# A change to a kernel

A Trainium2 kernel in raw Bass. Each change is traced through the code before it is run; then its result is given, and at the end why.

## The inputs

From the reference program:

~~~python
kernel_name = 'mk_recurrent_d2_jaxref_r8_5e4010'
~~~

The reference program's inputs, by name, type and shape:

~~~text
L0_attn_inputs: float32 [8, 1024, 128]
L0_attn_ln1_scale: float32 [128]
L0_attn_ln1_bias: float32 [128]
L0_attn_Wq: float32 [128, 16, 8]
L0_attn_bq: float32 [16, 8]
L0_attn_Wk: float32 [128, 16, 8]
L0_attn_bk: float32 [16, 8]
L0_attn_Wv: float32 [128, 16, 8]
L0_attn_bv: float32 [16, 8]
L0_attn_Wo: float32 [16, 8, 128]
L0_attn_bo: float32 [128]
L0_attn_ln2_scale: float32 [128]
L0_attn_ln2_bias: float32 [128]
L0_attn_W1: float32 [128, 512]
L0_attn_b1: float32 [512]
L0_attn_W2: float32 [512, 128]
L0_attn_b2: float32 [128]
L0_ffn_ln_gamma: float32 [128]
L0_ffn_ln_beta: float32 [128]
L0_ffn_abel_w: float32 [128, 128]
L0_ffn_abel_b: float32 [128]
L0_ffn_moe_gate_w: float32 [128, 8]
L0_ffn_moe_gate_b: float32 [8]
L0_ffn_ew1: float32 [8, 128, 256]
L0_ffn_eb1: float32 [8, 256]
L0_ffn_ew2: float32 [8, 256, 128]
L0_ffn_eb2: float32 [8, 128]
L0_ffn_gens: float32 [3, 128, 128]
L0_ffn_gc_w: float32 [256, 1]
L0_ffn_gc_b: float32 [1]
L1_attn_nu_log: float32 [32]
L1_attn_theta_log: float32 [32]
L1_attn_B_re: float32 [32, 128]
L1_attn_B_im: float32 [32, 128]
L1_attn_C_re: float32 [128, 32]
L1_attn_C_im: float32 [128, 32]
L1_attn_D_mat: float32 [128, 128]
L1_attn_W1: float32 [128, 512]
L1_attn_W2: float32 [512, 128]
L1_attn_res_logit: float32 []
L1_ffn_gate_w: float32 [128, 8]
L1_ffn_gate_b: float32 [8]
L1_ffn_rw1: float32 [8, 128, 256]
L1_ffn_rb1: float32 [8, 256]
L1_ffn_rw2: float32 [8, 128, 256]
L1_ffn_rb2: float32 [8, 256]
L1_ffn_rw3: float32 [8, 256, 128]
L1_ffn_rb3: float32 [8, 128]
L1_ffn_sw1: float32 [2, 128, 256]
L1_ffn_sb1: float32 [2, 256]
L1_ffn_sw2: float32 [2, 128, 256]
L1_ffn_sb2: float32 [2, 256]
L1_ffn_sw3: float32 [2, 256, 128]
L1_ffn_sb3: float32 [2, 128]
~~~

## The kernel

This version passes the check below. Parts that the changes do not touch are left out, as marked.

~~~python
from contextlib import ExitStack
import numpy as np
import concourse.bass as bass
from concourse import mybir
F32 = mybir.dt.float32
F32R = mybir.dt.float32r
I32 = mybir.dt.int32
ALU = mybir.AluOpType
ACT = mybir.ActivationFunctionType
AX = mybir.AxisListType
P = 128
B, S, D = 8, 1024, 128
T = S // P
C = 512
NC = S // C
TC = C // P
E = 8
NS = 2
HC = 2
MC = 4
KEPS = 0.001
N_STATE = 32
MAGIC = 12582912.0
HALF_PI_TURNS = 0.25
HIDDEN = []
for _c in range(NC):
    HIDDEN += [("E0", _c, e, k) for e in range(E) for k in range(HC)]
    HIDDEN += [("M0", _c, 0, k) for k in range(MC)]
for _c in range(NC):
    HIDDEN += [("E1", _c, e, k) for e in (*range(E, E + NS), *range(E)) for k in range(HC)]
    HIDDEN += [("M1", _c, 0, k) for k in range(MC)]
NH = len(HIDDEN)
RING = 6
SPLIT_RING = 4
LAG = 4
HOOKS = {
    0: ["TN.0"], 1: ["DEN.0"], 2: ["DEH.0"], 4: ["NUM.0"], 5: ["TN.1"], 6: ["O.0"], 7: ["LN2.0"], 8: ["DEN.1"], 9: ["DEH.1"], 10: ["NUM.1"],
    11: ["O.1"], 12: ["LN2.1", "AB.0"], 13: ["TX.0"], 14: ["TY.0"], 15: ["TX.1"], 17: ["AB.1"],
    19: ["EV.0"], 20: ["ROT.0"], 21: ["GT.0"], 22: ["MIX.0"], 23: ["SA.0"], 27: ["PA.0"], 29: ["TP.0"], 30: ["LN3.0"],
    31: ["TY.1"], 34: ["T3.0"], 35: ["GLB.0"], 37: ["RY.0"], 38: ["RZ.0"],
    39: ["EV.1"], 40: ["ROT.1"], 41: ["GT.1"], 42: ["WTB.0", "MIX.1"], 43: ["SA.1"], 46: ["PA.1"], 48: ["TP.1"],
    49: ["LN3.1", "BU.0"], 50: ["FO.0"], 52: ["Y.0", "NL.0"], 53: ["T3.1", "NL.1"], 54: ["GLB.1", "YS.0"], 55: ["RY.1"],
    56: ["RZ.1", "NZ.0"], 57: ["BU.1", "ZA.0"], 58: ["FO.1"], 60: ["Y.1"], 61: ["WTB.1"], 63: ["G1.0"], 64: ["S1.0"],
    65: ["YS.1"], 67: ["SB.0", "TF.0"], 68: ["PB.0", "FS.0"], 69: ["TF.1"], 70: ["TQ.0", "GA.0"], 71: ["TA.0"],
    72: ["TA.1"], 73: ["KV.0"], 74: ["RX.0"], 75: ["KV.1"], 76: ["RX.1"], 77: ["KV.2"], 79: ["KV.3"], 81: ["WT.0"],
    84: ["Q.0"], 87: ["G1.1"], 88: ["WT.1", "S1.1", "FS.1"], 91: ["SB.1", "PB.1", "KVA.0"], 92: ["TQ.1", "Q.1"],
}
NSLOT = max(max(HOOKS) + 1, NH + LAG)
STAGES = [_s for _j in sorted(HOOKS) for _s in HOOKS[_j]]
EARLY = [_s for _s in STAGES if _s.split(".")[0] in ("NL", "NZ", "ZA", "TA", "TF", "FS", "GA", "RX", "WT", "KV", "KVA", "Q")]
NEXT = [_s for _s in EARLY if _s.split(".")[0] not in ("NL", "NZ", "ZA", "FS", "RX")]
MISC = [_s for _s in STAGES if _s not in EARLY and _s.split(".")[0] not in
        ("LN2", "EV", "MIX", "SA", "PA", "LN3", "RY", "RZ", "DEH", "YS", "G1", "S1", "SB", "PB")]
BANKED = [_s for _s in STAGES if _s in NEXT or _s in MISC]
def up_uses(j):
    return 2 if HIDDEN[j][0] == "E1" else 1
UP_OF = [sum(up_uses(k) for k in range(j)) for j in range(NH)]
NUP = UP_OF[-1] + up_uses(NH - 1)
PRODUCTS = [sum(HIDDEN[k][0][0] == "E" and HIDDEN[k][2] < E for k in range(j + 1)) for j in range(NH)]
NPROD = PRODUCTS[-1]
SPLITS = [sum(HIDDEN[k][0][0] == "M" for k in range(j + 1)) for j in range(NH)]
NSPLIT = SPLITS[-1]
WB_OF, n_wb = {}, 0
for kind, c, e, k in HIDDEN:
    if kind[0] == "E" and e < E and k == 0:
        WB_OF[kind, c, e] = n_wb
        n_wb += 1
ACC = []
for kind, c, e, k in HIDDEN:
    if (kind, c) not in ACC:
        ACC.append((kind, c))
LAST = {kc: max(j for j in range(NH) if HIDDEN[j][:2] == kc) for kc in ACC}
FIRST = {kc: min(j for j in range(NH) if HIDDEN[j][:2] == kc) for kc in ACC}
VECS = {}
_n = 0
for _name, _w in (("ln1s", 1), ("ln1b", 1), ("gam", 1), ("bet", 1), ("ln2s", 1), ("ln2b", 1), ("bq", 1), ("b2", 1),
                  ("abb", 1), ("b1", MC), ("eb1", E * HC), ("rb1", E * HC), ("rb2", E * HC), ("sb1", NS * HC),
                  ("sb2", NS * HC), ("sb3", NS), ("nu", 1), ("theta", 1), ("gcb", 1), ("res", 1)):
    VECS[_name] = _n
    _n += _w
NVEC = _n
ROWS = {"bkv": 0, "gb0": 256, "gb1": 264, "bo": 272}
NROW = 400
W0 = {"ab": 0, "w1": 1, "w2": 1 + MC, "e1": 1 + 2 * MC}
NW0 = 1 + 2 * MC + E * HC
W1 = {"w1": NW0, "w2": NW0 + MC, "u1": NW0 + 2 * MC, "u2": NW0 + 2 * MC + (E + NS) * HC}
NW = NW0 + 2 * MC + 2 * (E + NS) * HC
DOWN = {"E0": 0, "E1": E * HC}
NDOWN = (2 * E + NS) * HC
MATS = ["wkv", "wkv_", "wq", "wo", "gca", "gcm", "bin", "cin", "dm"]
NMAT = len(MATS)
CONST = {"ident": (0, 128), "mask": (128, 128), "fold": (256, 128), "tie": (384, 64), "turn": (448, 1),
         "csign": (449, 1), "isign": (450, 1)}
NCONST = 451
# ... lines 95 to 110 left out
EXPM_TERMS = 9
EXPM_SQUARINGS = 4
EXPM_STEPS = EXPM_TERMS + EXPM_SQUARINGS + 2
N_VECTOR_STEPS, N_VECTOR_EARLY = 24, 11
N_POOL_STEPS, N_POOL_EARLY = 20, 13
class Count:
    def __init__(self, sem, per, start=0):
        self.s, self.per, self.start = sem, per, start
    def at(self, i, k):
        i, ahead = i if isinstance(i, tuple) else (i, 0)
        return i * self.per + (self.start + ahead * self.per + k)
EXP_C = [1.9875691500E-4, 1.3981999507E-3, 8.3334519073E-3, 4.1665795894E-2, 1.6666665459E-1, 5.0000001201E-1]
def parts_of_inverse_two_pi(n):
    two_pi = 2 * 314159265358979323846264338327950288419716939937510582097494
    x = (10 ** 59 << 200) // two_pi
    out = []
    for _ in range(n):
        drop = x.bit_length() - 12
        part = (x >> drop) << drop
        out.append(float(part) * 2.0 ** -200)
        x -= part
    return out
def fused_kernel(nc, x, wpack, wdown, mats, vecs, rows, gates, ebias, gens, consts, sel, steps, out):
    with ExitStack() as ctx:
        def sb(name, shape, dt=F32):
            return ctx.enter_context(nc.sbuf_tensor(name, shape, dt))
        def sem(name, per=0, start=0):
            return Count(ctx.enter_context(nc.semaphore(name)), per, start)
# ... lines 139 to 190 left out
        def flat(t):
            return t[:].rearrange("p a b -> p (a b)")
        def col(name, k=0):
            return vec[:, VECS[name] + k:VECS[name] + k + 1]
        ps = [ctx.enter_context(nc.psum_tensor(f"bank{n}", [P, C], F32)) for n in range(8)]
        acc_bank, wb_bank, up_bank, misc_bank = ps[0], (ps[1], ps[7]), ps[2:6], ps[6]
        ld_down = sem("ld_down")
        ld_con = sem("ld_con")
# ... lines 199 to 207 left out
        up_read = [sem(f"up_read{b}", NUP // 4) for b in range(4)]
        misc_full, misc_read = sem("misc_full", len(MISC)), sem("misc_read", len(MISC), 1)
        next_full, next_read = sem("next_full", len(NEXT)), sem("next_read", len(NEXT))
        acc_read = sem("acc_read", len(ACC))
# ... lines 212 to 226 left out
        logits_ready, exp_ready = sem("logits_ready", NC), sem("exp_ready", NC)
        v_ready = sem("v_ready", NC)
        y_hi, y_lo, g1_ready, p1_ready = sem("y_hi", NC), sem("y_lo", NC), sem("g1_ready", NC), sem("p1_ready", NC)
        NSTAGE = (NW + 7) // 8
        stage = [flat(hid)[:, h * 1024:(h + 1) * 1024].rearrange("p (m n) -> p m n", n=P) for h in range(2)]
        sel_f = flat(hid)[0:2 * E, 2048:3072]
        steps_, turns, turns_ = flat(x_tm), kv[:, 0:S], kv[:, S:2 * S]
        gen = flat(aT)[:, 0:6 * P].rearrange("p (k n) -> p k n", n=P)
        xp = flat(abT).rearrange("p (k n) -> p k n", n=P)
        xv = x.rearrange("b (t p) d -> b p t d", p=P)
        ov = out.rearrange("b (t p) d -> b p t d", p=P)
        def read_out(eng, i, name):
            order, read = (NEXT, next_read) if name in NEXT else (MISC, misc_read)
            eng.wait_ge(read.s, read.at(i, order.index(name) + 1))
        def slice_complete(eng, i, j):
            kind, c, e, k = HIDDEN[j]
            n = UP_OF[j] + up_uses(j) - 1
            if kind[0] == "E" and e < E:
                eng.wait_ge(hid_prod.s, hid_prod.at(i, PRODUCTS[j]))
            else:
                eng.wait_ge(up_read[n % 4].s, up_read[n % 4].at(i, n // 4 + 1))
        def acc_in(eng, i, kind, c):
            eng.wait_ge(hid_used.s, hid_used.at(i, LAST[kind, c] + 1))
        def acc_out(eng, i, kind, c):
            eng.wait_ge(acc_read.s, acc_read.at(i, ACC.index((kind, c)) + 1))
        def bank_of(eng, i, name):
            if name in NEXT:
                eng.wait_ge(next_full.s, next_full.at(i, NEXT.index(name) + 1))
                return misc_bank, next_read.s
            eng.wait_ge(misc_full.s, misc_full.at(i, MISC.index(name) + 1))
            return misc_bank, misc_read.s
        def mlp_input(kind, c):
            return (ghi[:], glo[:]) if kind[0] == "M" else (fhi[:, c, :], flo[:, c, :])
        block = ctx.enter_context(nc.Block())
        @block.sync
        def _(sp):
            sp.dma_start(zn[:], xv[0]).then_inc(z_loaded.s, 16)
            loads = ((con[:], consts), (vec[:], vecs), (row[:], rows), (gate[:], gates), (eb[:], ebias), (mat[:], mats),
                     (gen, gens), (steps_, steps), (sel_f, sel))
            for dst, src in loads:
                sp.dma_start(dst, src).then_inc(ld_con.s, 16)
            for g in range(NSTAGE):
                n = min(8, NW - 8 * g)
                if g >= 2:
                    sp.wait_ge(stage_used.s, g - 1)
                sp.dma_start(stage[g % 2][:, 0:n, :], wpack[:, 8 * g:8 * g + n, :]).then_inc(ld_w[g % 2].s, 16)
            sp.dma_start(down[:], wdown).then_inc(ld_down.s, 16)
            sp.wait_ge(setup_done.s, 2)
            sp.dma_start(x_tm[:], xv[0]).then_inc(x_loaded.s, 16)
            def store(i):
                for c in range(NC):
                    read_out(sp, i, f"TQ.{c}")
                    sp.dma_start(ov[i][:, c * TC:(c + 1) * TC, :], x_tm[:, c * TC:(c + 1) * TC, :]).then_inc(stored.s, 16)
            with sp.Fori(0, B - 1) as i:
                sp.wait_ge(misc_full.s, misc_full.at(i, MISC.index("TX.1") + 1))
                sp.wait_ge(y2_ready.s, y2_ready.at(i, NC))
                sp.dma_start(zn[:], xv[i + 1]).then_inc(z_loaded.s, 16)
                store(i)
                sp.wait_ge(stored.s, stored.at(i, 16 * NC))
                sp.dma_start(x_tm[:], xv[i + 1]).then_inc(x_loaded.s, 16)
            store(B - 1)
            sp.wait_ge(stored.s, 16 * NC * B)
        @block.gpsimd
        def _(pool):
# ... lines 291 to 293 left out
            def wide(t, n):
                return t.unsqueeze(len(t.shape)).to_broadcast([*t.shape, n])
            def rsqrt(o, a):
                e = power[:]
                for _ in range(len(a.shape) - 2):
                    e = e.unsqueeze(1)
                return g.tensor_tensor(o, a, e.to_broadcast(list(a.shape)), ALU.pow)
            def steps_of(sem_, i):
                done = [0]
                def do(ins):
                    done[0] += 1
                    ins.then_inc(sem_.s, 1)
                    pool.wait_ge(sem_.s, sem_.at(i, done[0]))
                return do, done
            holds = [0]
            def hold():
                k = 1 + holds[0] % 11
                holds[0] += 1
                g.tensor_tensor(pause[:, k:k + 1], power[:], power[:], ALU.add)
            def scalars(*args):
                hold()
                return g.tensor_scalar(*args)
            def scaled(dst, src, tiles, scale, sem_):
                for t in tiles:
                    last = g.tensor_scalar(dst[:, t, :], src[:, t, :], scale[:, t:t + 1], None, ALU.mult)
                last.then_inc(sem_.s, 1)
            def normalise(dst, src, tiles, m, r):
                hold()
                for t in tiles:
                    last = g.tensor_scalar(dst[:, t, :], src[:, t, :], m[:, t, 0:1], r[:, 0, t:t + 1],
                                           ALU.subtract, ALU.mult)
                return last
            def split_weights(do, c, sem_):
                hi = lw[:, c * TC:(c + 1) * TC, 0:E]
                do(scalars(hi.bitcast(F32R), wt, 1.0, 0.0, ALU.mult, ALU.add))
                g.tensor_tensor(lw[:, c * TC:(c + 1) * TC, E:2 * E], wt, hi, ALU.subtract).then_inc(sem_.s, 1)
            def early(s, n, i, do):
                base = s.split(".")[0]
                if base == "NZ":
                    var = nmv[:, :, 1]
                    pool.wait_ge(next_moments.s, next_moments.at(n, 1))
# ... lines 335 to 342 left out
                    if i is not None:
                        pool.wait_ge(misc_full.s, misc_full.at(i, MISC.index("TY.1") + 1))
                    hold()
                    scaled(zb, zn, range(T), nra[:, 1, :], zb_ready)
                elif base == "ZA":
                    if i is not None:
                        pool.wait_ge(misc_full.s, misc_full.at(i, MISC.index("T3.1") + 1))
                        hold()
                    scaled(za, zn, range(T), nra[:, 0, :], za_ready)
                elif base == "KV":
                    h = int(s[-1])
                    read_out(pool, n, s)
                    scalars(kvt[:, 2 * h:2 * h + 2, 0:P], kvt[:, 2 * h:2 * h + 2, 0:P], 0.0, KEPS, ALU.max,
                                    ALU.add).then_inc(phi_k.s, 1)
                elif base == "RX":
                    c, q = int(s[-1]), cmp1[:, 0, 0:TC, :]
                    if c == 0:
# ... lines 360 to 367 left out
            def stage_pool(s, i, do):
                base, c = s.split(".")[0], int(s[-1])
                tiles = range(c * TC, (c + 1) * TC)
                if base in ("LN2", "LN3"):
                    ready, eps, dst, src, sem_ = ((moments2, 1e-6, zb, zn, y2_ready) if base == "LN2" else
                                                  (moments3, 1e-5, za, x_tm, z3_ready))
# ... lines 374 to 393 left out
            def c_(n):
                return one[:, n:n + 1]
            def step(ins):
                count[0] += 1
                ins.then_inc(gamma_step.s, 1)
                pool.wait_ge(gamma_step.s, count[0])
                k, off = divmod(count[0] - GAMMA_FIRST, GAMMA_EVERY)
                if off == 0 and 0 <= k < len(between):
                    early(between[k], 0, None, do_first)
            def add(o, a, b):
                step(g.tensor_tensor(c_(o), c_(a), c_(b), ALU.add))
            def sub(o, a, b):
                step(g.tensor_tensor(c_(o), c_(a), c_(b), ALU.subtract))
            def mul(o, a, b):
                step(g.tensor_tensor(c_(o), c_(a), c_(b), ALU.mult))
            def lin(o, a, scale, shift=0.0):
                step(g.tensor_scalar(c_(o), c_(a), float(scale), float(shift), ALU.mult, ALU.add))
            U1, U2 = 10, 11
            def two_sum(s, e, a, b):
                add(s, a, b)
                sub(U1, s, a)
                sub(U2, s, U1)
                sub(U2, a, U2)
                sub(U1, b, U1)
                add(e, U2, U1)
            def cut(h, l, a):
                lin(U1, a, 4097.0)
                sub(l, U1, a)
                sub(h, U1, l)
                sub(l, a, h)
            def two_product(p, e, a, ah, al, b, bh, bl):
                mul(p, a, b)
                mul(U1, ah, bh)
                sub(e, U1, p)
                for x, y in ((ah, bl), (al, bh), (al, bl)):
                    mul(U1, x, y)
                    add(e, e, U1)
            def constant(o, value):
                step(g.memset(c_(o), float(value)))
            def near(value):
                hi = float(np.float32(value))
                return hi, float(value) - hi
            def top12(value):
                t = np.float32(np.float32(value) * np.float32(4097.0))
                hi = np.float32(t - np.float32(t - np.float32(value)))
                return float(hi), float(value) - float(hi)
            do_first, _ = steps_of(pool_early, 0)
            POOL_EARLY = [s for s in EARLY if s.split(".")[0] in ("NZ", "ZA", "KV", "RX")]
# ... lines 442 to 445 left out
            H, L = 7, 8
# ... lines 447 to 459 left out
            RH, RL, RA, RB = 18, 19, 20, 21
            two_sum(RH, RL, 16, 17)
            cut(RA, RB, RH)
            ZH, ZL, ZA, ZB = 22, 23, 24, 25
# ... lines 464 to 468 left out
            WH, WL, WA, WB = 26, 27, 28, 29
# ... lines 470 to 499 left out
            COS, SIN, M = 35, 36, 3
            add(COS, 17, 16)
            VH, VL, VA, VB = 37, 38, 39, 40
            two_product(VH, VL, RH, RA, RB, ZH, ZA, ZB)
            mul(12, RH, ZL)
            add(VL, VL, 12)
# ... lines 506 to 529 left out
            MX, MN, Y, Q = 41, 42, 43, 44
# ... lines 531 to 546 left out
            A, RS = 45, 46
# ... lines 548 to 569 left out
            def batch(i, more):
                do, done = steps_of(pool_step, i)
                do_early, done_early = steps_of(pool_early, (i, 1))
                for s in STAGES:
                    if s not in EARLY:
                        stage_pool(s, i, do)
                    elif more:
                        early(s, (i, 1), i, do_early)
                assert done[0] == N_POOL_STEPS and done_early[0] in (0, N_POOL_EARLY), ("pool", done, done_early)
# ... lines 579 to 581 left out
            batch(B - 1, False)
        @block.tensor
        def _(pe):
            mm, tr = nc.tensor.matmul, nc.tensor.transpose
            def expm_products(n):
                pe.wait_ge(expm_ready.s, n + 1)
                if n < EXPM_TERMS - 1:
                    for m in range(3):
                        last = mm(ps[0][:, m * P:(m + 1) * P], gen[:, 3 + m, :], xp[:, m, :], start=True, stop=True)
                elif n == EXPM_TERMS - 1:
                    for m in range(3):
                        last = tr(ps[1][:, m * P:(m + 1) * P], xp[:, m, :], ident)
                elif n < EXPM_TERMS + EXPM_SQUARINGS:
                    for m in range(3):
                        mm(ps[0][:, m * P:(m + 1) * P], xp[:, 3 + m, :], xp[:, m, :], start=True, stop=True)
                        last = mm(ps[1][:, m * P:(m + 1) * P], xp[:, m, :], xp[:, 3 + m, :], start=True, stop=True)
                elif n == EXPM_TERMS + EXPM_SQUARINGS:
                    last = mm(ps[0][:, 0:P], xp[:, 1, :], xp[:, 3, :], start=True, stop=True)
                else:
                    last = mm(ps[0][:, 0:P], xp[:, 6, :], xp[:, 2, :], start=True, stop=True)
                last.then_inc(expm_product.s, 1)
            def take(name, i):
                early_ = name in NEXT
                n = BANKED.index(name)
                if early_ and isinstance(i, int):
                    before = [s for s in BANKED[:n] if s in NEXT]
                elif not early_ and isinstance(i, int):
                    before = [s for s in BANKED[:n] if s in MISC]
                else:
                    before = BANKED[:n]
                if before:
                    s, now = before[-1], i[0] if early_ and isinstance(i, tuple) else i
                    read_out(pe, (now, 1) if s in NEXT and not isinstance(i, int) else i if s in NEXT else now, s)
                elif not early_:
                    read_out(pe, i, NEXT[-1])
                return misc_bank
            def filled(name, last):
                last.then_inc(next_full.s if name in NEXT else misc_full.s, 1)
            def transposes(name, i, src, c):
                bank = take(name, i)
                for t in range(TC):
                    last = tr(bank[:, t * P:(t + 1) * P], src[:, c * TC + t, :], ident)
                filled(name, last)
            def back(name, i, src, c):
                bank = take(name, i)
                for t in range(TC):
                    last = tr(bank[:, t * P:(t + 1) * P], src[:, c, t * P:(t + 1) * P], ident)
                filled(name, last)
            def turn_weights(name, i, c):
                bank = take(name, i)
                for t in range(TC):
                    last = tr(bank[0:2 * E, t * P:(t + 1) * P], lw[:, c * TC + t, :], ident)
                filled(name, last)
            def logits(name, i, src, tiles, layer):
                bank = take(name, i)
                for t in tiles:
                    o = t % len(tiles)
                    last = mm(bank[:, o * E:(o + 1) * E], src[:, t // TC, (t % TC) * P:(t % TC + 1) * P],
                              gate[:, layer, :], start=True, stop=True)
                filled(name, last)
            def three(bank, w, parts, start, stop):
                hi, lo = parts
                mm(bank, whi[:, w, :], hi, start=start, stop=False)
                mm(bank, whi[:, w, :], lo, start=False, stop=False)
                return mm(bank, wlo[:, w, :], hi, start=False, stop=stop)
            def early(s, n, i):
                base, c = s.split(".")[0], int(s[-1])
                if base == "TA":
                    pe.wait_ge(za_ready.s, za_ready.at(n, 1))
                    transposes(s, n, za, c)
                elif base == "TF":
                    pe.wait_ge(zb_ready.s, zb_ready.at(n, 1))
                    transposes(s, n, zb, c)
                elif base == "KV":
                    bank = take(s, n)
                    for h in range(2):
# ... lines 658 to 660 left out
                    filled(s, last)
                elif base == "GA":
                    logits(s, n, sT, range(T), 0)
                elif base == "WT":
                    pe.wait_ge(weights0_ready.s, weights0_ready.at(n, c + 1))
                    turn_weights(s, n, c)
                elif base == "KVA":
                    pe.wait_ge(phi_k.s, phi_k.at(n, T // 2))
                    bank = take(s, n)
# ... lines 670 to 674 left out
            def stage_pe(s, i):
                base, c = s.split(".")[0], int(s[-1])
                if base == "TN":
                    pe.wait_ge(zn_ready.s, zn_ready.at(i, 1))
                    transposes(s, i, zn, c)
                elif base == "DEN":
                    read_out(pe, i, NEXT[-1])
                    filled(s, mm(take(s, i)[:], kvb[:, 1, :], qT[:, c, :], start=True, stop=True))
                elif base == "NUM":
                    filled(s, mm(take(s, i)[:], kvb[:, 0, :], qT[:, c, :], start=True, stop=True))
                elif base == "O":
# ... lines 686 to 689 left out
                    filled(s, last)
                elif base == "AB":
                    pe.wait_ge(f_lo.s, f_lo.at(i, c + 1))
                    filled(s, three(take(s, i)[:], W0["ab"], (fhi[:, c, :], flo[:, c, :]), True, True))
                elif base == "TY":
                    pe.wait_ge(y2_ready.s, y2_ready.at(i, c + 1))
                    transposes(s, i, zb, c)
                elif base == "TX":
                    transposes(s, i, zn, c)
                elif base == "ROT":
                    acc_out(pe, i, "E0", c)
                    filled(s, mm(take(s, i)[:], rot[:], tmp[0], start=True, stop=True))
                elif base == "GT":
                    bank = take(s, i)
                    mm(bank[:], mat[:, 4, :], abT[:, c, :], start=True, stop=False)
                    filled(s, mm(bank[:], mat[:, 5, :], tmp[1], start=False, stop=True))
                elif base == "TP":
                    pe.wait_ge(p0_ready.s, p0_ready.at(i, c + 1))
                    back(s, i, sT, c)
                elif base == "T3":
                    pe.wait_ge(z3_ready.s, z3_ready.at(i, c + 1))
                    transposes(s, i, za, c)
                elif base == "GLB":
                    logits(s, i, aT, range(c * TC, (c + 1) * TC), 1)
                elif base == "WTB":
                    pe.wait_ge(weights1_ready.s, weights1_ready.at(i, c + 1))
                    turn_weights(s, i, c)
                elif base == "BU":
                    filled(s, mm(take(s, i)[:], mat[:, 6, :], aT[:, c, :], start=True, stop=True))
                elif base == "FO":
                    filled(s, mm(take(s, i)[:], fold, tmp[0], start=True, stop=True))
                elif base == "Y":
# ... lines 722 to 724 left out
                    filled(s, mm(bank[:], mat[:, 8, :], aT[:, c, :], start=False, stop=True))
                elif base == "TQ":
                    pe.wait_ge(p1_ready.s, p1_ready.at(i, c + 1))
                    back(s, i, aT, c)
# ... lines 729 to 746 left out
            def broadcast(j, i):
                kind, c, e, k = HIDDEN[j]
                if kind[0] == "M" or e >= E or k:
                    return
                if e == 0:
                    read_out(pe, i, f"WT.{c}" if kind == "E0" else f"WTB.{c}")
                n = WB_OF[kind, c, e]
                if n >= 2:
                    pe.wait_ge(hid_prod.s, hid_prod.at(i, PRODUCTS[j] - 1 - HC))
                mm(wb_bank[n % 2][:], selr[:, e, :], wT[:, c, :], start=True, stop=True).then_inc(wb_full.s, 1)
            def down_project(j, i):
                kind, c, e, k = HIDDEN[j]
# ... lines 759 to 796 left out
        def _(act):
# ... lines 798 to 805 left out
            def early(s, n, i):
                base, c = s.split(".")[0], int(s[-1])
                if base == "TA":
                    bank, read = bank_of(act, n, s)
                    a_(nT[:, c, :], bank[:], ACT.Identity, scale=col("ln1s"), bias=col("ln1b")).then_inc(read, 1)
                elif base == "TF":
                    if i is not None:
                        act.wait_ge(y_lo.s, y_lo.at(i, c + 1))
                    bank, read = bank_of(act, n, s)
                    a_(sT[:, c, :], bank[:], ACT.Identity, scale=col("gam"), bias=col("bet")).then_inc(read, 1)
                elif base == "FS":
                    read_out(act, n, f"TF.{c}")
                    if i is not None:
                        act.wait_ge(up_full.s, up_full.at(i, UP_OF[LAST["E1", c]] + 2))
                    a_(fhi[:, c, :], sT[:, c, :], ACT.Copy).then_inc(f_hi.s, 1)
                elif base == "GA":
                    act.wait_ge(margin_ready.s, margin_ready.at(n, 1))
                    a_(sm[:, 1, :], sm[:, 0, :], ACT.Tanh, scale=0.5).then_inc(margin_tanh.s, 1)
                elif base == "WT":
                    bank, read = bank_of(act, n, s)
                    a_(wT[:, c, :], bank[0:2 * E, :], ACT.Copy).then_inc(read, 1)
            def stage_act(s, i):
                base, c = s.split(".")[0], int(s[-1])
                if base == "TN":
                    bank, read = bank_of(act, i, s)
                    a_(aT[:, c, :], bank[:], ACT.Copy).then_inc(read, 1)
                elif base == "TX":
                    bank, read = bank_of(act, i, s)
                    act.wait_ge(f_lo.s, f_lo.at(i, c + 1))
                    a_(sT[:, c, :], bank[:], ACT.Copy).then_inc(read, 1)
                elif base == "AB":
                    bank, read = bank_of(act, i, s)
                    a_(abT[:, c, :], bank[:], ACT.Gelu, bias=col("abb")).then_inc(read, 1)
                elif base == "TY":
                    bank, read = bank_of(act, i, s)
                    if c:
                        act.wait_ge(y2_lo.s, y2_lo.at(i, c))
                    a_(tmp[3], bank[:], ACT.Identity, scale=col("ln2s"), bias=col("ln2b")).then_inc(read, 1)
                    read_out(act, i, s)
                    a_(ghi[:], tmp[3], ACT.Copy).then_inc(y2_hi.s, 1)
                elif base == "ROT":
                    bank, read = bank_of(act, i, s)
                    a_(tmp[1], bank[:], ACT.Copy).then_inc(read, 1)
                elif base == "GT":
                    bank, read = bank_of(act, i, s)
                    a_(tmp[2], bank[:], ACT.Tanh, scale=0.5, bias=one[:, 72:73]).then_inc(read, 1)
                elif base == "PA":
                    act.wait_ge(ffn_ready.s, ffn_ready.at(i, c + 1))
                    a_(tmp[2], tmp[1], ACT.Tanh, scale=0.5).then_inc(ffn_tanh.s, 1)
                elif base == "T3":
                    bank, read = bank_of(act, i, s)
                    a_(aT[:, c, :], bank[:], ACT.Copy)
                    a_(fhi[:, c, :], bank[:], ACT.Copy).then_inc(n3_hi.s, 1)
                elif base == "GLB":
                    act.wait_ge(logits_ready.s, logits_ready.at(i, c + 1))
                    a_(lg[:, c * TC:(c + 1) * TC, :], lg[:, c * TC:(c + 1) * TC, :], ACT.Exp).then_inc(exp_ready.s, 1)
                elif base == "WTB":
                    bank, read = bank_of(act, i, s)
                    a_(wT[:, c, :], bank[0:2 * E, :], ACT.Copy).then_inc(read, 1)
                elif base == "Y":
                    bank, read = bank_of(act, i, s)
                    a_(sT[:, c, :], bank[:], ACT.Copy).then_inc(read, 1)
                elif base == "G1":
                    acc_in(act, i, "E1", c)
                    a_(abT[:, c, :], acc_bank[:], ACT.Identity, bias=one[:, 74:75]).then_inc(acc_read.s, 1)
                elif base == "S1":
                    acc_out(act, i, "E1", c)
                    a_(abT[:, c, :], abT[:, c, :], ACT.Silu).then_inc(g1_ready.s, 1)
                elif base == "YS":
                    read_out(act, i, f"Y.{c}")
                    if c:
                        act.wait_ge(up_full.s, up_full.at(i, UP_OF[LAST["M1", c - 1]] + 1))
                    a_(ghi[:], sT[:, c, :], ACT.Copy).then_inc(y_hi.s, 1)
            def activate(j, i):
                kind, c, e, k = HIDDEN[j]
                n = UP_OF[j]
                act.wait_ge(up_full.s, up_full.at(i, n + up_uses(j)))
                if j >= RING:
                    act.wait_ge(hid_used.s, hid_used.at(i, j - RING + 1))
                f, b = {"E0": (ACT.Gelu, col("eb1", e * HC + k) if e < E else 0.0),
                        "M0": (ACT.Gelu_apprx_tanh, col("b1", k)),
                        "M1": (ACT.Gelu_apprx_tanh, 0.0),
                        "E1": (ACT.Silu, col("rb1", e * HC + k) if e < E else col("sb1", (e - E) * HC + k))}[kind]
                a_(hid[:, j % RING, :], up_bank[n % 4][:], f, bias=b).then_inc(up_read[n % 4].s, 1)
            def high(j, i):
                if HIDDEN[j][0][0] != "M":
                    return
                m = SPLITS[j] - 1
                slice_complete(act, i, j)
                if m >= SPLIT_RING:
                    act.wait_ge(hid_used.s, hid_used.at(i, SPLITS.index(m - SPLIT_RING + 1) + 1))
                a_(hhi[:, m % SPLIT_RING, :], hid[:, j % RING, :], ACT.Copy).then_inc(hid_hi.s, 1)
            def batch(i, more):
                for j in range(NSLOT):
                    if j < NH:
                        activate(j, i)
                    if 1 <= j <= NH:
                        high(j - 1, i)
                    for s in HOOKS.get(j, []):
                        if s not in EARLY:
                            stage_act(s, i)
                        elif more:
                            early(s, (i, 1), i)
            for s in EARLY:
                early(s, 0, None)
            act.wait_ge(setup_done.s, 2)
            with act.Fori(0, B - 1) as i:
                batch(i, True)
            batch(B - 1, False)
        @block.vector
        def _(dve):
            v = nc.vector
            count = [0]
            def one_(n, w=1):
                return one[:, n:n + w]
            low_parts = [0]
            def low_part():
                g = low_parts[0]
                low_parts[0] += 1
                n = min(8, NW - 8 * g)
                dve.wait_ge(w_hi.s, g + 1)
                v.tensor_tensor(wlo[:, 8 * g:8 * g + n, :], stage[g % 2][:, 0:n, :],
                                whi[:, 8 * g:8 * g + n, :].bitcast(F32), ALU.subtract).then_inc(stage_used.s, 1)
            def pro(ins):
                count[0] += 1
                ins.then_inc(setup_step.s, 1)
                dve.wait_ge(setup_step.s, count[0])
                if count[0] % 8 == 0 and low_parts[0] < NSTAGE:
                    low_part()
            def rounded(dst, src):
                pro(v.tensor_scalar(dst, src, MAGIC, -MAGIC, ALU.add, ALU.add))
            nc_ = [0]
            def expm_step(ins):
                nc_[0] += 1
                ins.then_inc(expm_ready.s, 1)
                dve.wait_ge(expm_ready.s, nc_[0])
            def eye(k):
                return ident.rearrange("p (a n) -> p a n", a=1).to_broadcast([P, k, P])
# ... lines 944 to 946 left out
            def expm_part(n):
# ... lines 948 to 956 left out
                elif n == EXPM_TERMS + EXPM_SQUARINGS:
                    expm_step(v.tensor_copy(xp[:, 6, :], ps[0][:, 0:P]))
                else:
                    pro(v.tensor_copy(rot[:], ps[0][:, 0:P]))
            def exponential(dst, src, w, base):
# ... lines 962 to 981 left out
            def steps_of(sem_, i):
                done = [0]
                def do(ins):
                    done[0] += 1
                    ins.then_inc(sem_.s, 1)
                    dve.wait_ge(sem_.s, sem_.at(i, done[0]))
                return do, done
            def wide(t, n):
                return t.unsqueeze(len(t.shape)).to_broadcast([*t.shape, n])
            def ranks(do, c):
                q = lg[:, c * TC:(c + 1) * TC, :]
                other = q.unsqueeze(2).to_broadcast([P, TC, E, E])
                own = q.unsqueeze(3).to_broadcast([P, TC, E, E])
                v.tensor_tensor(cmp1, other, own, ALU.is_gt)
                do(v.tensor_tensor(cmp2, other, own, ALU.is_ge))
                do(v.tensor_tensor(cmp2, cmp2, tie.to_broadcast([P, TC, E, E]), ALU.mult))
                do(v.tensor_tensor(cmp1, cmp1, cmp2, ALU.max))
                do(v.tensor_reduce(rank, cmp1, AX.X, ALU.add))
            def moments(do, src, tiles, st, m, sem_):
                for t in tiles:
                    last = v.bn_stats(st[:, t, :], src[:, t, :])
                do(last)
                v.memset(pause[:, 0:1], 0.0)
                for t in tiles:
                    last = v.bn_aggr(m[:, t, :], st[:, t, :])
                if sem_ is not None:
                    last.then_inc(sem_.s, 1)
            def early(s, n, i, do):
                base, c = s.split(".")[0], int(s[-1])
                if base == "NL":
                    dve.wait_ge(z_loaded.s, z_loaded.at(n, 16))
                    moments(do, zn, range(c * TC, (c + 1) * TC), stat, nmv, next_moments if c else None)
                elif base == "FS":
                    dve.wait_ge(f_hi.s, f_hi.at(n, c + 1))
                    v.tensor_tensor(flo[:, c, :], sT[:, c, :], fhi[:, c, :].bitcast(F32), ALU.subtract).then_inc(f_lo.s, 1)
                elif base == "KV":
                    bank, read = bank_of(dve, n, s)
                    bkv = row[:, 0:256].unsqueeze(1).to_broadcast([P, 2, 256])
# ... lines 1020 to 1066 left out
            NP_ = 6
# ... lines 1068 to 1080 left out
            A_, B_ = turns, turns_
# ... lines 1082 to 1106 left out
            dve.sem_inc(setup_done.s, 2)
            def stage_dve(s, i, do):
                base, c = s.split(".")[0], int(s[-1])
                tiles = range(c * TC, (c + 1) * TC)
# ... lines 1111 to 1113 left out
                elif base == "DEH":
                    v.reciprocal(tmp[c][:, C // 2:C], misc_bank[:, C // 2:C]).then_inc(misc_read.s, 1)
                elif base == "NUM":
                    bank, read = bank_of(dve, i, s)
                    read_out(dve, i, f"DEN.{c}")
                    v.tensor_tensor(qT[:, c, :], bank[:], tmp[c], ALU.mult).then_inc(read, 1)
                elif base == "O":
# ... lines 1121 to 1124 left out
                    v.tensor_tensor(z, z, bank[:].rearrange("p (t n) -> p t n", n=P), ALU.add).then_inc(read, 1)
                elif base == "LN2":
                    read_out(dve, i, f"O.{c}")
                    moments(do, zn, tiles, stat, mv, moments2)
                elif base == "TY":
                    dve.wait_ge(y2_hi.s, y2_hi.at(i, c + 1))
                    v.tensor_tensor(glo[:], tmp[3], ghi[:].bitcast(F32), ALU.subtract).then_inc(y2_lo.s, 1)
                elif base == "EV":
                    acc_in(dve, i, "E0", c)
                    v.tensor_copy(tmp[0], acc_bank[:]).then_inc(acc_read.s, 1)
                elif base == "SA":
                    acc_in(dve, i, "M0", c)
                    v.scalar_tensor_tensor(out=sT[:, c, :], in0=acc_bank[:], scalar=col("b2"), in1=sT[:, c, :],
                                           op0=ALU.add, op1=ALU.add).then_inc(acc_read.s, 1)
                elif base == "PA":
                    acc_out(dve, i, "M0", c)
                    dve.wait_ge(g0_ready.s, g0_ready.at(i, c + 1))
                    v.scalar_tensor_tensor(out=sT[:, c, :], in0=sT[:, c, :], scalar=0.5, in1=abT[:, c, :],
                                           op0=ALU.mult, op1=ALU.mult).then_inc(p0_ready.s, 1)
                elif base in ("TP", "TQ"):
                    bank, read = bank_of(dve, i, s)
                    if s == "TP.0":
                        dve.wait_ge(x_loaded.s, x_loaded.at(i, 16))
                    z = x_tm[:, c * TC:(c + 1) * TC, :]
                    v.tensor_tensor(z, z, bank[:].rearrange("p (t n) -> p t n", n=P), ALU.add).then_inc(read, 1)
                elif base == "LN3":
                    read_out(dve, i, f"TP.{c}")
                    moments(do, x_tm, tiles, stat, mv, moments3)
                elif base == "T3":
                    bank, read = bank_of(dve, i, s)
                    dve.wait_ge(n3_hi.s, n3_hi.at(i, c + 1))
                    v.tensor_tensor(flo[:, c, :], bank[:], fhi[:, c, :].bitcast(F32), ALU.subtract).then_inc(read, 1)
                elif base == "GLB":
                    bank, read = bank_of(dve, i, s)
                    q = lg[:, c * TC:(c + 1) * TC, :]
# ... lines 1160 to 1165 left out
                    v.tensor_tensor(q, q, wide(m, E), ALU.subtract).then_inc(logits_ready.s, 1)
                elif base == "RY":
                    q, m = lg[:, c * TC:(c + 1) * TC, :], sm[:, 2, c * TC:(c + 1) * TC]
                    dve.wait_ge(exp_ready.s, exp_ready.at(i, c + 1))
                    do(v.tensor_reduce(m, q, AX.X, ALU.add))
                    do(v.reciprocal(m, m))
                    do(v.tensor_tensor(q, q, wide(m, E), ALU.mult))
                elif base == "RZ":
                    ranks(do, c)
                    v.tensor_scalar(rank, rank, 2.0, None, ALU.is_lt).then_inc(ranked1.s, 1)
                elif base == "BU":
                    bank, read = bank_of(dve, i, s)
                    if c == 0:
                        dve.wait_ge(table_ready.s, 1)
                    v.scalar_tensor_tensor(out=tmp[0], in0=bank[:], scalar=one_(13), in1=table[:, c * C:(c + 1) * C],
                                           op0=ALU.mult, op1=ALU.mult).then_inc(read, 1)
                elif base == "FO":
                    bank, read = bank_of(dve, i, s)
                    v.tensor_tensor_scan(tmp[1], one_(3).to_broadcast([P, C]), bank[:], 0.0 if c == 0 else one_(76),
                                         ALU.mult, ALU.add).then_inc(read, 1)
                    read_out(dve, i, s)
                    v.tensor_copy(one_(76), tmp[1][:, C - 1:C])
                    v.tensor_tensor(tmp[2], table[:, c * C:(c + 1) * C], tmp[1], ALU.mult).then_inc(v_ready.s, 1)
                elif base == "YS":
                    dve.wait_ge(y_hi.s, y_hi.at(i, c + 1))
                    v.tensor_tensor(glo[:], sT[:, c, :], ghi[:].bitcast(F32), ALU.subtract).then_inc(y_lo.s, 1)
                elif base == "SB":
                    acc_in(dve, i, "M1", c)
                    v.scalar_tensor_tensor(out=aT[:, c, :], in0=acc_bank[:], scalar=one_(71), in1=aT[:, c, :],
                                           op0=ALU.mult, op1=ALU.add).then_inc(acc_read.s, 1)
                elif base == "PB":
                    acc_out(dve, i, "M1", c)
                    dve.wait_ge(g1_ready.s, g1_ready.at(i, c + 1))
                    v.tensor_tensor(aT[:, c, :], aT[:, c, :], abT[:, c, :], ALU.mult).then_inc(p1_ready.s, 1)
            def multiply(j, i):
                kind, c, e, k = HIDDEN[j]
                if kind[0] == "M":
                    return
                n = UP_OF[j]
                h = hid[:, j % RING, :]
                dve.wait_ge(up_read[n % 4].s, up_read[n % 4].at(i, n // 4 + 1))
                if kind == "E1":
                    n += 1
                    bias = col("rb2", e * HC + k) if e < E else col("sb2", (e - E) * HC + k)
                    v.scalar_tensor_tensor(out=h, in0=up_bank[n % 4][:], scalar=bias, in1=h,
                                           op0=ALU.add, op1=ALU.mult).then_inc(up_read[n % 4].s, 1)
                    if e >= E:
                        return
                    dve.wait_ge(up_read[n % 4].s, up_read[n % 4].at(i, n // 4 + 1))
                dve.wait_ge(wb_full.s, wb_full.at(i, WB_OF[kind, c, e] + 1))
                v.tensor_tensor(h, h, wb_bank[WB_OF[kind, c, e] % 2][:], ALU.mult).then_inc(hid_prod.s, 1)
            def low(j, i):
                if HIDDEN[j][0][0] != "M":
                    return
                m = SPLITS[j] - 1
                dve.wait_ge(hid_hi.s, hid_hi.at(i, m + 1))
                v.tensor_tensor(hlo[:, m % SPLIT_RING, :], hid[:, j % RING, :], hhi[:, m % SPLIT_RING, :].bitcast(F32),
                                ALU.subtract).then_inc(hid_lo.s, 1)
            def batch(i, more):
                do, done = steps_of(vector_step, i)
                do_early, done_early = steps_of(vector_early, (i, 1))
                for j in range(NSLOT):
                    if j < NH:
                        multiply(j, i)
                    if 1 <= j <= NH:
                        low(j - 1, i)
                    for s in HOOKS.get(j, []):
                        if s not in EARLY:
                            stage_dve(s, i, do)
                        elif more:
                            early(s, (i, 1), i, do_early)
                assert done[0] == N_VECTOR_STEPS and done_early[0] in (0, N_VECTOR_EARLY), ("dve", done, done_early)
            with dve.Fori(0, B - 1) as i:
                batch(i, True)
            batch(B - 1, False)
def kernel(**inputs):
    import numpy as _np
    import concourse.bacc as _bacc
    from concourse.bass_utils import run_bass_kernel_spmd as _run
    a = {k: _np.asarray(v) for k, v in inputs.items()}
    def m(name):
        return a[name]
    def cat(parts, axis=0):
        return _np.ascontiguousarray(_np.concatenate(parts, axis=axis))
    def up(w):
        return _np.transpose(w, (1, 0, 2)).reshape(P, -1, P)
    def down(w):
        return _np.transpose(w.reshape(-1, P, D), (1, 0, 2))
    def cols(v):
        return v.reshape(-1, P).T
    def every(v):
        return _np.broadcast_to(v.reshape(1, -1), (P, v.size))
    wpack = cat([m("L0_ffn_abel_w").reshape(P, 1, P), m("L0_attn_W1").reshape(P, MC, P), down(m("L0_attn_W2")),
                 up(m("L0_ffn_ew1")), m("L1_attn_W1").reshape(P, MC, P), down(m("L1_attn_W2")),
                 up(m("L1_ffn_rw1")), up(m("L1_ffn_sw1")), up(m("L1_ffn_rw2")), up(m("L1_ffn_sw2"))], axis=1)
    wdown = cat([down(m("L0_ffn_ew2")), down(m("L1_ffn_rw3")), down(m("L1_ffn_sw3"))], axis=1)
    gc = m("L0_ffn_gc_w").reshape(2, D)
    bre, bim = m("L1_attn_B_re").T, m("L1_attn_B_im").T
# ... lines 1264 to 1286 left out
    args = [nc.dram_tensor(k, v.shape, F32, kind="ExternalInput").ap() for k, v in arrays.items()]
    args.append(nc.dram_tensor("y_out", (B, S, D), F32, kind="ExternalOutput").ap())
# ... lines 1289 to 1292 left out
~~~

## The check

Each version is built for the chip and then run in the instruction-level simulator with its race detector on. The run must end, and the outputs must be finite and agree with the reference within bounds. A version can fail by a data race, a semaphore race, a deadlock, NaN or inf, wrong values, a read of memory that it has not written, or a refusal by the build. The simulator fills memory that was never written with NaN and refuses most reads of bytes that still belong to an earlier tile. The race detector takes semaphore waits and drains, with what follows from them, as order. Queue order serves between TensorE's matmuls and transposes, except in the row-tile case below; on another engine it does not order a compute instruction's write after an earlier compute instruction's read, whatever the distance. It also counts as data races, when nothing orders them, two engines on one PSUM bank and 32-partition quadrant, reads included; two matmuls from different row tiles of one tiling mode into one bank and quadrant; and two Pool instructions in which different Q7 cores both read or both write the same 16 partitions, the cores being counted from each operand's start partition. A wait on an engine's compute instruction covers its earlier compute instructions. Most reads of SBUF or PSUM bytes last written under another tensor's name are refused, padding included.

## Change 1, to the kernel above

~~~diff
--- before.py
+++ after.py
@@ -34,16 +34,16 @@
 SPLIT_RING = 4
 LAG = 4
 HOOKS = {
-    0: ["TN.0"], 1: ["DEN.0"], 2: ["DEH.0"], 4: ["NUM.0"], 5: ["TN.1"], 6: ["O.0"], 7: ["LN2.0"], 8: ["DEN.1"], 9: ["DEH.1"], 10: ["NUM.1"],
-    11: ["O.1"], 12: ["LN2.1", "AB.0"], 13: ["TX.0"], 14: ["TY.0"], 15: ["TX.1"], 17: ["AB.1"],
-    19: ["EV.0"], 20: ["ROT.0"], 21: ["GT.0"], 22: ["MIX.0"], 23: ["SA.0"], 27: ["PA.0"], 29: ["TP.0"], 30: ["LN3.0"],
-    31: ["TY.1"], 34: ["T3.0"], 35: ["GLB.0"], 37: ["RY.0"], 38: ["RZ.0"],
+    0: ["TN.0"], 1: ["DEN.0"], 2: ["DEH.0"], 5: ["NUM.0"], 6: ["TN.1"], 7: ["O.0"], 8: ["LN2.0"], 9: ["DEN.1"],
+    10: ["DEH.1"], 12: ["NUM.1"], 13: ["O.1"], 14: ["TY.0", "LN2.1"], 15: ["TX.0"], 16: ["AB.0"], 17: ["TX.1"],
+    18: ["AB.1"], 19: ["EV.0"], 20: ["ROT.0"], 21: ["GT.0"], 22: ["MIX.0"], 23: ["SA.0"], 27: ["PA.0"], 29: ["TP.0"],
+    30: ["LN3.0"], 31: ["TY.1"], 35: ["T3.0"], 36: ["GLB.0"], 37: ["RY.0"], 38: ["RZ.0"],
     39: ["EV.1"], 40: ["ROT.1"], 41: ["GT.1"], 42: ["WTB.0", "MIX.1"], 43: ["SA.1"], 46: ["PA.1"], 48: ["TP.1"],
     49: ["LN3.1", "BU.0"], 50: ["FO.0"], 52: ["Y.0", "NL.0"], 53: ["T3.1", "NL.1"], 54: ["GLB.1", "YS.0"], 55: ["RY.1"],
-    56: ["RZ.1", "NZ.0"], 57: ["BU.1", "ZA.0"], 58: ["FO.1"], 60: ["Y.1"], 61: ["WTB.1"], 63: ["G1.0"], 64: ["S1.0"],
-    65: ["YS.1"], 67: ["SB.0", "TF.0"], 68: ["PB.0", "FS.0"], 69: ["TF.1"], 70: ["TQ.0", "GA.0"], 71: ["TA.0"],
-    72: ["TA.1"], 73: ["KV.0"], 74: ["RX.0"], 75: ["KV.1"], 76: ["RX.1"], 77: ["KV.2"], 79: ["KV.3"], 81: ["WT.0"],
-    84: ["Q.0"], 87: ["G1.1"], 88: ["WT.1", "S1.1", "FS.1"], 91: ["SB.1", "PB.1", "KVA.0"], 92: ["TQ.1", "Q.1"],
+    56: ["RZ.1", "NZ.0"], 57: ["BU.1", "ZA.0"], 59: ["FO.1"], 61: ["Y.1"], 62: ["WTB.1"], 63: ["G1.0"], 64: ["S1.0"],
+    65: ["YS.1"], 67: ["SB.0", "TF.0"], 68: ["PB.0", "FS.0"], 69: ["TF.1"], 70: ["TQ.0"], 71: ["GA.0"], 72: ["TA.0"],
+    73: ["TA.1"], 74: ["KV.0"], 75: ["RX.0"], 76: ["KV.1"], 77: ["RX.1"], 78: ["KV.2"], 80: ["KV.3"], 82: ["WT.0"],
+    84: ["Q.0"], 87: ["G1.1"], 88: ["WT.1", "S1.1", "FS.1"], 89: ["KVA.0"], 91: ["SB.1", "PB.1", "Q.1"], 92: ["TQ.1"],
 }
 NSLOT = max(max(HOOKS) + 1, NH + LAG)
 STAGES = [_s for _j in sorted(HOOKS) for _s in HOOKS[_j]]
@@ -51,6 +51,7 @@
 NEXT = [_s for _s in EARLY if _s.split(".")[0] not in ("NL", "NZ", "ZA", "FS", "RX")]
 MISC = [_s for _s in STAGES if _s not in EARLY and _s.split(".")[0] not in
         ("LN2", "EV", "MIX", "SA", "PA", "LN3", "RY", "RZ", "DEH", "YS", "G1", "S1", "SB", "PB")]
+LAST_STAGE = MISC[-1]
 BANKED = [_s for _s in STAGES if _s in NEXT or _s in MISC]
 def up_uses(j):
     return 2 if HIDDEN[j][0] == "E1" else 1
@@ -254,7 +255,7 @@
                 eng.wait_ge(next_full.s, next_full.at(i, NEXT.index(name) + 1))
                 return misc_bank, next_read.s
             eng.wait_ge(misc_full.s, misc_full.at(i, MISC.index(name) + 1))
-            return misc_bank, misc_read.s
+            return wb_bank[1] if name == LAST_STAGE else misc_bank, misc_read.s
         def mlp_input(kind, c):
             return (ghi[:], glo[:]) if kind[0] == "M" else (fhi[:, c, :], flo[:, c, :])
         block = ctx.enter_context(nc.Block())
@@ -609,11 +610,14 @@
                     before = [s for s in BANKED[:n] if s in MISC]
                 else:
                     before = BANKED[:n]
+                if name == LAST_STAGE:
+                    return wb_bank[1]
                 if before:
                     s, now = before[-1], i[0] if early_ and isinstance(i, tuple) else i
                     read_out(pe, (now, 1) if s in NEXT and not isinstance(i, int) else i if s in NEXT else now, s)
                 elif not early_:
                     read_out(pe, i, NEXT[-1])
+                    pe.wait_ge(misc_read.s, misc_read.at(i, 0))
                 return misc_bank
             def filled(name, last):
                 last.then_inc(next_full.s if name in NEXT else misc_full.s, 1)
@@ -899,9 +903,14 @@
                 for j in range(NSLOT):
                     if j < NH:
                         activate(j, i)
+                    for s in HOOKS.get(j, []):
+                        if s.split(".")[0] == "G1":
+                            stage_act(s, i)
                     if 1 <= j <= NH:
                         high(j - 1, i)
                     for s in HOOKS.get(j, []):
+                        if s.split(".")[0] == "G1":
+                            continue
                         if s not in EARLY:
                             stage_act(s, i)
                         elif more:
@@ -1227,9 +1236,14 @@
                 for j in range(NSLOT):
                     if j < NH:
                         multiply(j, i)
+                    for s in HOOKS.get(j, []):
+                        if s.split(".")[0] in ("EV", "SA", "SB"):
+                            stage_dve(s, i, do)
                     if 1 <= j <= NH:
                         low(j - 1, i)
                     for s in HOOKS.get(j, []):
+                        if s.split(".")[0] in ("EV", "SA", "SB"):
+                            continue
                         if s not in EARLY:
                             stage_dve(s, i, do)
                         elif more:
~~~

### Trace

1. The diff in order.
 - HOOKS: new slots. In order, TY.0 moves ahead of LN2.1, TX.0 and AB.0; TX.0 moves ahead of AB.0; KVA.0 moves ahead of SB.1 and PB.1; Q.1 moves ahead of TQ.1. Others shift by a slot or two.
 - `LAST_STAGE = MISC[-1]`: new name.
 - `bank_of`: that stage is read from `wb_bank[1]` (ps[7]), semaphore misc_read.
 - `take`: that stage gets ps[7] with no wait; the first misc stage gains a wait `misc_read.at(i, 0)`.
 - ACT batch: G1 runs before `high(j - 1)`.
 - DVE batch: EV, SA, SB run before `low(j - 1)`.

2. Which stage is last? Slot 91 holds SB.1, PB.1, Q.1 and slot 92 holds TQ.1. SB and PB are excluded from MISC and Q is in EARLY, so `MISC[-1]` is TQ.1. The `bank_of` return parses as `(wb_bank[1] if ... else misc_bank), misc_read.s`, a pair as before. Both banks are [P, 512] fp32, so `back` fits its four 128-column transposes and DVE reads a legal single PSUM input.

3. Is ps[7] free when TQ.1 writes it? There are 4 groups of 8 broadcasts, n = 0..31; n = 31 (E1, c=1, e=7, j = 82 and 83) is the last in ps[7]. Its readers are `multiply(82)` and `multiply(83)` on DVE in slots 82 and 83. Before TQ.1, PE executes `pe.wait_ge(p1_ready.s, p1_ready.at(i, c + 1))`, incremented by PB.1 on DVE in slot 91. A wait on that instruction covers the earlier DVE reads. PE's own older writes have queue order. Closed, including the bank conflict question.

4. Is TQ.1's read finished before ps[7] is written again? The next writer is broadcast n = 1 of the next batch, at j = 2, and `if n >= 2` gives it no wait. Q.1 now precedes TQ.1 on DVE, so `NEXT[-1]` does not cover TQ.1. The added wait is on misc_read, start 1: at(i, 0) = i*len(MISC) + 1. For i = 1 this is len(MISC) + 1, exactly the value that `read_out(..., "TQ.1")` uses in batch 0. For i = 0 it is 1, the setup value already included in every misc_read wait. For i = 7 the integer form is 7*len + 1. Only TN.0 has an empty `before` among misc stages, so the wait stands in slot 0. The PE batch loop is left out; if `broadcast(2)` were issued before TN.0 it would escape. The slot limits show little lead: WTB.0 is at 42 and its broadcast is j = 44, so the lead is at most two slots. A lead of two with broadcasts ahead of stages would be needed, and no printed line shows that.

5. Can misc_read be met by mixed increments? TQ.1 skips waiting for the previous misc read, TQ.0. Both are read on DVE by the same branch, so their increments are ordered. In the looped batches GA.0 also waits for TQ.0's read. In the last batch the DVE order alone suffices. The store waits for TQ.0 and TQ.1 counts stay exact, with TQ.1 still last in MISC.

6. Does misc_bank remain protected without TQ.1? Slot tail: WT.1, KVA.0, Q.1, TQ.1. `take` for Q.1 has KVA.0 as `before[-1]`, KVA.0 has WT.1, and TN.0 waits for Q.1 through `NEXT[-1]`. In the last batch TQ.1 is outside the chain and nothing follows. KVA.0 two slots earlier waits `phi_k`; its inputs KV.3 come at slot 80. DEN and NUM, which read kvb for this batch, ended by slot 12. The bodies of KVA and Q are left out.

7. TY.0 before TX.0 and AB.0: PE waits `y2_ready.at(i, 1)`, which Pool's LN2.0 raises from the DVE moments of slot 8. LN2.1 on DVE now follows TY.0 in slot 14; does TY.0 need LN2.1? It waits y2_hi = c+1 = 1, from ACT's TY.0, which needs only the bank. No cycle. ghi is last read by M1 products of the previous batch, whose up_full ACT has already awaited in `activate`. TY.1 still waits y2_lo.

8. TX.0 and TX.1 transpose zn after O.0 and O.1. PE's take of TY.0 waits for O.1's read, so the DVE updates of zn precede both. Sync waits for TX.1 in misc_full and both y2_ready before reloading zn; TX.1 still follows TX.0, so both transposes are covered.

9. AB.0 at 16: its operands fhi, flo chunk 0 are next overwritten by T3.0 at 35, whose bank wait follows AB.0's completion. Its output abT chunk 0 is first read by GT.0 at 21. TX.0's ACT write to sT waits f_lo, so FS's DVE read is done. T3.0, GLB.0 and the RY.0, RZ.0 chain still precede WTB.0 at 42; Y.1 at 61 precedes YS.1 at 65, WTB.1 at 62 precedes j = 68.

10. Could G1 ahead of `high` hang? G1.0, slot 63, waits hid_used 60, meaning `down_project(59)`, which by LAG 4 belongs to slot 63. It needs product 59, done by DVE in slot 59. `high(62)` feeds down 62, slot 66. `activate(63)` has already run, so up banks for j = 64 and 65 are released. G1.1, slot 87, waits for down 83; `high(86)` feeds slot 90. No cycle.

11. EV.0 (19) waits for down 15 and defers `low(18)`, wanted in slot 22. SA.0 (23) waits for down 19; `low(19)` ran in slot 20. EV.1 (39) waits for 35, `low(38)` is wanted at 42. SA.1 (43) waits for 39, `low(39)` ran in slot 40. SB.0 (67) waits for 63 and SB.1 (91) for 87, with lows in slots 64 and 88. None needs a deferred low. These stages do not call `do`, and each runs once because of the `continue`, so the step asserts hold. SB.1 still comes before PB.1.

12. Pool's early order remains NZ, ZA, KV.0, RX.0, KV.1, RX.1, KV.2, KV.3, so those counts are unchanged.

13. Forecast: no fault follows from the printed lines. The riskiest access is TQ.1 in ps[7]; p1_ready closes its front and `misc_read.at(i, 0)` its back. The residual risk is the unprinted PE slot order.

Verdict before the run: it passes the check (chance of passing: 84 in 100).

### Result

The version passed the check.

## Why change 1 passed

A near version failed with a semaphore race:

~~~text
SemaphoreRace: Activation (I-3595) increments semaphore 125:misc_read from 35 to 36 and is not ordered after SP (I-6442)'s wait for it >= 35, which can be met by DVE (I-5941) (incremented it to 35) and also by this update: on hardware the wait may pass after either.
~~~

From that version to this one:

~~~diff
--- before.py
+++ after.py
@@ -618,4 +618,5 @@
                 elif not early_:
                     read_out(pe, i, NEXT[-1])
+                    pe.wait_ge(misc_read.s, misc_read.at(i, 0))
                 return misc_bank
             def filled(name, last):
~~~

The weakest place is the turn of the batch. MISC has 34 stages and `misc_read` starts at 1, so batch 0's TQ.1 read on DVE brings it to 35, which SP's `read_out(sp, i, f"TQ.{c}")` awaits before storing. The next increment is ACT's for TN.0 of batch 1.

In the starting kernel TQ.1 preceded Q.1 and shared `misc_bank`, so `take` for Q.1 waited for TQ.1's read, and TN.0 waited for Q.1's through `NEXT[-1]`. Now Q.1 comes first and TQ.1 sits in `wb_bank[1]`, so that chain no longer includes TQ.1.

The near version lacks only `pe.wait_ge(misc_read.s, misc_read.at(i, 0))`. Its message fits exactly: Activation increments 35 to 36, SP waits for 35, and either DVE's or Activation's update can meet that wait. The message does not name the stages; TN.0 and TQ.1 follow from the count. With the line, `at(1, 0)` is 35: PE starts TN.0 only after DVE's increment, and ACT's read waits for PE, so only DVE can bring the value to 35.

The deciding rule, that a wait must not be satisfiable by different unordered increments, comes from the message. By the code, the line also holds back later broadcasts into `wb_bank[1]`, if PE issues them after TN.0; that order is not printed.

On a chip. No chip run of this version is shown, and a pass in the simulator leaves that open.

The trace in hindsight. Step 4 decided it: it found that `NEXT[-1]` no longer covers TQ.1 and that `at(i, 0)` equals TQ.1's value, 35 for i = 1. It used this only for reuse of ps[7]. Step 5 asked about mixed increments but compared only TQ.0 with TQ.1, both on DVE; the pair in the message is DVE's TQ.1 and, likely, ACT's TN.0 of the next batch, which the line in step 4 also orders. That risk was left unnamed.

Steps 4, 6 and 10 lean on left-out PE lines. The pass settles, for the simulator, step 4's doubt about `broadcast(2)` issued before TN.0.

To carry over. When the last stage of a loop leaves a shared buffer's wait chain, check its semaphore as well as its memory: the next trip's first increment, here from another engine, must be ordered after the last one that a third engine still awaits, or after that engine's wait.
